# A change to a kernel

A Trainium2 kernel in raw Bass. Each change is traced through the code before it is run; then its result is given, and at the end why.

## The inputs

The reference program's inputs, by name, type and shape:

~~~text
x: float32 [16, 256, 256]
ctx_1024: float32 [16, 256, 256]
L0_attn_w_qkv: float32 [256, 768]
L0_attn_w_out: float32 [256, 256]
L0_xattn_igate_kernel: float32 [768, 4]
L0_xattn_igate_bias: float32 [4]
L0_xattn_fgate_kernel: float32 [768, 4]
L0_xattn_fgate_bias: float32 [4]
L0_xattn_outnorm_scale: float32 [256]
L0_ffn_centroids: float32 [16, 256]
L0_ffn_expert_biases: float32 [16]
L0_ffn_Wr: float32 [16, 256, 256]
L0_ffn_br: float32 [16, 256]
L0_ffn_Ws: float32 [2, 256, 256]
L0_ffn_bs: float32 [2, 256]
~~~

## The kernel

This version passes the check below. Parts that the changes do not touch are left out, as marked.

~~~python
import concourse.bass as bass
from concourse import mybir
from contextlib import ExitStack
from collections import namedtuple
B, T, C = 16, 256, 256
NT = T // 128
CH = C // 128
NHA, DA = 16, C // 16
NP = NHA // 2
NHX, DX = 4, C // 4
NE, NS = 16, 2
WS = 64.0
NEG = -1e30
PB = 4
JOBS = 6
Seq = namedtuple("Seq", "n half par")
LAGS = 6
def decoder_layer(nc, x, ctx, w_qkv, w_out, igk, igb, fgk, fgb, onorm, centT, ebias, WrT, br, WsT, bs, rope_cos, rope_sin, out):
    f32, f16, bf16, u32 = mybir.dt.float32, mybir.dt.float16, mybir.dt.bfloat16, mybir.dt.uint32
    ALU, ACT, AX = mybir.AluOpType, mybir.ActivationFunctionType, mybir.AxisListType
    stack = ExitStack()
    with stack:
        def sb(name, shape, dt=f32):
            return stack.enter_context(nc.sbuf_tensor(name, shape, dt))
        def sem(name):
            return stack.enter_context(nc.semaphore(name))
        ident = sb("ident", [128, 128])
        ident16 = sb("ident16", [128, 128], f16)
# ... lines 29 to 50 left out
        cent_l = sb("cent_l", [128, CH, NE], f16)
        ebias_bc = sb("ebias_bc", [128, NE])
        ball = sb("ball", [NE + NS, C])
        estage = sb("estage", [128, 2, CH, C])
        ew_h = sb("ew_h", [128, CH, NE + 1, C], f16)
        ew_l = sb("ew_l", [128, CH, NE + 1, C], f16)
        xin = [sb(f"xin{i}", [128, NT, C]) for i in range(2)]
        p_stats = sb("p_stats", [128, NT, 6])
        p_mv = sb("p_mv", [128, NT, 2])
# ... lines 60 to 68 left out
        kst = sb("kst", [128, NT, NHA, 64], f16)
        qT = [sb(f"qT{i}", [128, NP, T], f16) for i in range(2)]
        kT = [sb(f"kT{i}", [128, NP, T], f16) for i in range(2)]
        v17 = [sb(f"v17_{i}", [128, NT, NHA, DA + 1]) for i in range(2)]
        xres = [sb(f"xres{i}", [128, NT, C]) for i in range(2)]
        qmT = sb("qmT", [128, NP, T], f16)
        probs = [sb(f"probs{j}", [128, 1024]) for j in range(PB)]
        rec = sb("rec", [128, NT, NHA])
        o_n = sb("o_n", [128, NT, C])
        oT_h = sb("oT_h", [128, NT, CH, 128], f16)
# ... lines 79 to 136 left out
        acc = sb("acc", [128, NT, 2, C])
        fin = [sb(f"fin{i}", [128, NT, C]) for i in range(2)]
        ring = [stack.enter_context(nc.psum_tensor(f"ring{i}", [128, 1024], f32)) for i in range(2)]
        proj = stack.enter_context(nc.psum_tensor("proj", [128, 512], f32))
        tp = stack.enter_context(nc.psum_tensor("tp", [128, 512], f32))
        obank = stack.enter_context(nc.psum_tensor("obank", [128, 512], f32))
        rbank = stack.enter_context(nc.psum_tensor("rbank", [128, 512], f32))
        tp16 = tp[:, :].bitcast(f16).rearrange("p (a q) -> p a q", a=NP)
        w_in, pool_ready, w_hi, w_lo, g_sum, zeros_in = map(sem, ("w_in", "pool_ready", "w_hi", "w_lo", "g_sum", "zeros_in"))
        misc_in, dve_held, pe_held, pool_held, dve_g, pool_g = map(sem, ("misc_in", "dve_held", "pe_held", "pool_held", "dve_g", "pool_g"))
        x_in, xres_in, ctx_in = ([sem(f"{n}{i}") for i in range(2)] for n in ("x_in", "xres_in", "ctx_in"))
        names = ("p_var p_rstd p_xn p_xT p_xh p_xl p_qk p_roped p_rot p_hi p_lo p_tr p_te p_vp p_vev dve_p pool_p "
                 "s_done m_done q_rt q_rte t_done e_done k_done av_done n_done o_t o_h o_l w_done x1_done dve_q "
                 "c_cp r_var r_rstd r_xn r_tr r_th r_tl r_g r_ga r_sc r_at r_ac r_mb r_e r_em r_qk r_c r_h r_hn "
                 "r_gv r_gr r_n x2_done dve_r act_r pool_r").split()
        (p_var, p_rstd, p_xn, p_xT, p_xh, p_xl, p_qk, p_roped, p_rot, p_hi, p_lo, p_tr, p_te, p_vp, p_vev, dve_p, pool_p,
         s_done, m_done, q_rt, q_rte, t_done, e_done, k_done, av_done, n_done, o_t, o_h, o_l, w_done, x1_done, dve_q,
         c_cp, r_var, r_rstd, r_xn, r_tr, r_th, r_tl, r_g, r_ga, r_sc, r_at, r_ac, r_mb, r_e, r_em, r_qk, r_c, r_h, r_hn,
         r_gv, r_gr, r_n, x2_done, dve_r, act_r, pool_r) = map(sem, names)
        e_in = [sem("e_in0"), sem("e_in1")]
        e_ws, e_hi, e_lo = map(sem, ("e_ws", "e_hi", "e_lo"))
        (f_var, f_rstd, f_u, f_xu, f_ut, f_uh, f_ul, f_rt, f_lg, f_sh, f_ex, f_g, f_gt, f_gte, f_base, f_quad, f_comb, f_fin,
         f_baseread, dve_f, pool_f) = map(sem, ("f_var f_rstd f_u f_xu f_ut f_uh f_ul f_rt f_lg f_sh f_ex f_g f_gt f_gte "
                                                "f_base f_quad f_comb f_fin f_baseread dve_f pool_f").split())
        out_sent = [sem("out_sent0"), sem("out_sent1")]
        def wait(eng, s, value):
            if not isinstance(value, int) or value > 0:
                eng.wait_ge(s, value)
        def held(eng, s):
            eng.sem_inc(s, 1)
        def pipeline(body, engine, lags=LAGS, peel=6):
            def step(i):
                return [Seq(i - d, (i - d) // 2, (i - d) % 2) if 0 <= i - d < B else None for d in range(lags)]
            for i in range(peel):
                body(step(i))
            with engine.Fori(peel // 2, B // 2) as it:
                for u in range(2):
                    body([Seq(it * 2 + (u - d), it + (u - d) // 2, (u - d) % 2) for d in range(lags)])
            for i in range(B, B + lags - 1):
                body(step(i))
        USES = {
# ... lines 178 to 192 left out
        def bank_free(pe, bank, name, seqs):
            uses = USES[bank]
            at = [u[0] for u in uses].index(name)
            now = next(s.n + d for d, s in enumerate(seqs) if s is not None)
            for back in range(1, len(uses) + 1):
                _, lag, s, per, count = uses[(at - back) % len(uses)]
                n = now - lag - int(at < back)
                if not isinstance(n, int) or 0 <= n < B:
                    wait(pe, s, n * per + count)
                    return
        block = stack.enter_context(nc.Block())
        x_v = x.rearrange("b (t p) c -> b p t c", p=128)
        ctx_v = ctx.rearrange("b (t p) c -> b p t c", p=128)
        out_v = out.rearrange("b (t p) c -> b p t c", p=128)
        EXPERTS = NE + NS
        @block.sync
        def _(sp):
            sp.dma_start(xin[0][:], x_v[0]).then_inc(x_in[0], 16)
            sp.dma_start(wstage[:], w_qkv.rearrange("(c p) n -> p c n", p=128)).then_inc(w_in, 16)
            sp.dma_start(cos_t[:], rope_cos).then_inc(w_in, 16)
            sp.dma_start(sin_t[:], rope_sin).then_inc(w_in, 16)
            sp.dma_start(wostage[:], w_out.rearrange("(c p) n -> p c n", p=128)).then_inc(w_in, 16)
            sp.dma_start(gstage[:, 0], igk.rearrange("(c p) n -> p c n", p=128)).then_inc(w_in, 16)
            sp.dma_start(gstage[:, 1], fgk.rearrange("(c p) n -> p c n", p=128)).then_inc(w_in, 16)
            sp.dma_start(cent32[:], centT.rearrange("(c p) n -> p c n", p=128)).then_inc(w_in, 16)
            sp.wait_ge(zeros_in, 1)
            sp.dma_start(gbias[0:NHX, :], igb.rearrange("(h a) -> h a", a=1)).then_inc(misc_in, 16)
            sp.dma_start(gbias[32:32 + NHX, :], fgb.rearrange("(h a) -> h a", a=1)).then_inc(misc_in, 16)
            sp.dma_start(onorm_bc[:], onorm.partition_broadcast(128)).then_inc(misc_in, 16)
            sp.dma_start(ebias_bc[:], ebias.partition_broadcast(128)).then_inc(misc_in, 16)
            sp.dma_start(ball[0:NE, :], br).then_inc(misc_in, 16)
            sp.dma_start(ball[NE:NE + NS, :], bs).then_inc(misc_in, 16)
            def expert(k):
                if k >= 2:
                    sp.wait_ge(e_lo, k - 1)
                src = WrT[:, k] if k < NE else WsT[:, k - NE]
                sp.dma_start(estage[:, k % 2], src.rearrange("(c p) o -> p c o", p=128)).then_inc(e_in[k % 2], 16)
            sent = [0]
            def body(seqs):
                b = seqs[7]
                if b:
                    sp.wait_ge(f_fin, 2 * b.n + 2)
                    sp.dma_start(out_v[b.n], fin[b.par][:]).then_inc(out_sent[b.par], 16)
                b = seqs[0]
                if b and not (isinstance(b.n, int) and b.n == 0):
                    wait(sp, p_xn, b.n - 1)
                    sp.dma_start(xin[b.par][:], x_v[b.n]).then_inc(x_in[b.par], 16)
                b = seqs[2]
                if b:
                    wait(sp, x1_done, 2 * (b.n - 1))
                    sp.dma_start(xres[b.par][:], x_v[b.n]).then_inc(xres_in[b.par], 16)
                b = seqs[3]
                if b:
                    wait(sp, r_tr, b.n - 1)
                    wait(sp, c_cp, b.n - 1)
                    sp.dma_start(ctx_t[b.par][:], ctx_v[b.n]).then_inc(ctx_in[b.par], 16)
                if seqs[0] and isinstance(seqs[0].n, int):
                    for _ in range(4):
                        if sent[0] < EXPERTS:
                            expert(sent[0])
                            sent[0] += 1
            pipeline(body, nc.sync, lags=8, peel=8)
            for i in range(2):
                sp.wait_ge(out_sent[i], 16 * (B // 2))
        @block.gpsimd
        def _(pool):
# ... lines 259 to 276 left out
            g.memset(kst[:], 0.0)
            for i in range(2):
                g.memset(qst[i][:], 0.0)
                g.memset(v17[i][:], 1.0)
                g.memset(ctx65[i][:], 1.0)
            g.iota(iota16[:], pattern=[[1, NE]], base=0, channel_multiplier=0,
                   allow_small_or_imprecise_dtypes=True).then_inc(zeros_in, 1)
            pool.wait_ge(zeros_in, 3)
            g.memset(kst[:, :, :, 3 * DA:3 * DA + 1], 1.0)
            g.tensor_copy(ident16[:], ident[:])
# ... lines 287 to 296 left out
            def p_rstd_step(b):
                rstd(p_rs[:], p_ve[:], p_mv[:, :, 1], NT, 1e-5, p_var, b.n + 1,
                     lambda i: link(i, pool_p, b, 1, "p"), p_rstd)
# ... lines 300 to 302 left out
            def mask_probs(b, j):
                pool.wait_ge(e_done, JOBS * b.n + j + 1)
                held(pool, pool_held)
                if j < 2:
                    view = probs[j % PB][:, :].rearrange("p (a q) -> p a q", q=128)
                    pattern = [[0, 8], [1, 128]]
                else:
                    view = probs[j % PB][:, :].rearrange("p (a k q) -> p a k q", k=2, q=128)[:, :, 1, :]
                    pattern = [[0, 4], [1, 128]]
                g.affine_select(out=view, in_=view, compare_op=ALU.is_ge, fill=0.0, base=0, pattern=pattern,
                                channel_multiplier=-1).then_inc(k_done, 1)
            def ctx_copy(b):
                pool.wait_ge(ctx_in[b.par], 16 * (b.half + 1))
                wait(pool, r_h, 2 * (b.n - 1))
                held(pool, pool_held)
                for t in range(NT):
                    last = g.tensor_copy(ctx65[b.par][:, t, :, 0:DX], ctx_t[b.par][:, t].rearrange("p (h d) -> p h d", h=NHX))
                last.then_inc(c_cp, 1)
# ... lines 321 to 340 left out
            def f_sum(b):
                pool.wait_ge(f_u, b.n + 1)
                wait(pool, f_fin, 2 * (b.n - 1))
                g.tensor_tensor(xu[b.par][:], u_t[:], x2[:], ALU.add).then_inc(f_xu, 1)
            split = [0]
            def split_expert(k):
                if k == NE:
                    return split_shared()
                pool.wait_ge(e_in[k % 2], 16 * (k // 2 + 1))
                w, hi, lo = estage[:, k % 2], ew_h[:, :, k], ew_l[:, :, k]
                g.tensor_scalar(w, w, WS, None, ALU.mult).then_inc(e_ws, 1)
                pool.wait_ge(e_ws, k + 1)
                g.tensor_copy(hi, w).then_inc(e_hi, 1)
                pool.wait_ge(e_hi, k + 1)
                g.tensor_tensor(lo, w, hi, ALU.subtract).then_inc(e_lo, 1)
            def split_shared():
                for i in range(2):
                    pool.wait_ge(e_in[i], 16 * (NE // 2 + 1))
                w, hi, lo = estage[:, 0], ew_h[:, :, NE], ew_l[:, :, NE]
                g.tensor_tensor(w, w, estage[:, 1], ALU.add).then_inc(e_ws, 1)
                pool.wait_ge(e_ws, NE + 1)
                g.tensor_scalar(w, w, WS, None, ALU.mult).then_inc(e_ws, 1)
                pool.wait_ge(e_ws, NE + 2)
                g.tensor_copy(hi, w).then_inc(e_hi, 1)
                pool.wait_ge(e_hi, NE + 1)
                g.tensor_tensor(lo, w, hi, ALU.subtract).then_inc(e_lo, 1)
            def some_experts(count):
                for _ in range(count):
                    if split[0] <= NE:
                        split_expert(split[0])
                        split[0] += 1
            pool.wait_ge(misc_in, 96)
            def body(seqs):
                l0, l1, l2, l3, l4, l5 = seqs
                if l0: p_rstd_step(l0)
                if l3: r_rstd_step(l3)
                if l2: mask_probs(l2, 5)
                if l3: ctx_copy(l3)
                if l4: h_rstd_step(l4)
                if l1: mask_probs(l1, 0)
                if l4: finish_r(l4)
                if l1: mask_probs(l1, 1)
                if l4: f_rstd_step(l4)
                if l3: mask_E(l3)
                if l1: mask_probs(l1, 2)
                if l4: f_sum(l4)
                if l1: mask_probs(l1, 3)
                if l1: mask_probs(l1, 4)
                if l0 and isinstance(l0.n, int): some_experts(4)
            pipeline(body, nc.gpsimd)
        @block.scalar
        def _(act):
# ... lines 393 to 403 left out
            a.activation(wo_h[:], wostage[:], ACT.Copy, scale=WS)
            a.activation(gw_h[:], gsum[:], ACT.Copy, scale=WS)
            a.activation(cent_h[:], cent32[:], ACT.Copy, scale=WS).then_inc(w_hi, 1)
            def xT_hi(b):
                act.wait_ge(p_xT, b.n + 1)
                wait(act, p_vp, 2 * b.n)
                a.activation(xT_h[:].rearrange("p c q -> p (c q)"), tp[:], ACT.Copy).then_inc(p_xh, 1)
            def high_parts(b, t):
                act.wait_ge(p_rot, 2 * b.n + t + 1)
                wait(act, q_rt, 2 * (b.n - 2) + t + 1)
                wait(act, p_tr, 4 * (b.n - 1) + 2 * t + 2)
                q_to = qst[b.par][:, t].rearrange("p h (a s) -> p h a s", a=2)[:, :, :, 0:DA]
                k_to = kst[:, t, :, 0:2 * DA].rearrange("p h (a s) -> p h a s", a=2)
                a.activation(q_to, rot[:, 0].unsqueeze(2).broadcast_to([128, NHA, 2, DA]), ACT.Copy)
                a.activation(k_to, rot[:, 1].unsqueeze(2).broadcast_to([128, NHA, 2, DA]), ACT.Copy).then_inc(p_hi, 1)
            def transposed(b, n):
                t, is_k = divmod(n, 2)
                act.wait_ge(p_tr, 4 * b.n + n + 1)
                wait(act, t_done if is_k else s_done, JOBS * (b.n - 1))
                dst = (kT if is_k else qT)[b.par]
                a.activation(dst[:, :, bass.ts(t, 128)], tp16, ACT.Copy).then_inc(p_te, 1)
            def v_out(b, t):
                act.wait_ge(p_vp, 2 * b.n + t + 1)
                wait(act, av_done, JOBS * (b.n - 1))
                a.activation(v17[b.par][:, t, :, 0:DA], proj[:, 0:C].rearrange("p (h d) -> p h d", h=NHA), ACT.Copy,
                             scale=1.0 / WS).then_inc(p_vev, 1)
            def retransposed(b, t):
                act.wait_ge(q_rt, 2 * b.n + t + 1)
                wait(act, t_done, JOBS * (b.n - 1) + (2 if t == 0 else JOBS))
                a.activation(qmT[:, :, bass.ts(t, 128)], tp16, ACT.Copy).then_inc(q_rte, 1)
            def exp_job(b, j):
                act.wait_ge(t_done, JOBS * b.n + j + 1)
                wait(act, av_done, JOBS * b.n + j - PB + 1 if j >= PB else JOBS * (b.n - 1) + (j + PB if j + PB < JOBS else j) + 1)
                a.activation(probs[j % PB][:], ring[1][:], ACT.Exp, scale=DA ** -0.5).then_inc(e_done, 1)
            def oT_hi(b, t):
                act.wait_ge(o_t, 2 * b.n + t + 1)
                wait(act, w_done, 2 * (b.n - 1) + t + 1)
                a.activation(oT_h[:, t].rearrange("p c q -> p (c q)"), tp[:, 0:C], ACT.Copy).then_inc(o_h, 1)
            def tr_hi(b):
                act.wait_ge(r_tr, b.n + 1)
# ... lines 444 to 475 left out
            def gT_out(b):
                act.wait_ge(f_gt, b.n + 1)
                wait(act, f_base, 2 * b.n)
                a.activation(gT[:], rbank[0:NE + NS, 128:128 + T].rearrange("p (t q) -> p t q", t=NT), ACT.Copy).then_inc(f_gte, 1)
            def body(seqs):
                l0, l1, l2, l3, l4, l5 = seqs
                if l2: exp_job(l2, 5)
                if l5: gT_out(l5)
                if l0: xT_hi(l0)
                if l3: tr_hi(l3)
                if l1: retransposed(l1, 0)
                if l1: exp_job(l1, 0)
                if l2: oT_hi(l2, 0)
                if l0: high_parts(l0, 0)
                if l0: v_out(l0, 0)
                if l3: gate_acts(l3)
                if l1: exp_job(l1, 1)
                if l0: transposed(l0, 0)
                if l2: oT_hi(l2, 1)
                if l0: high_parts(l0, 1)
                if l3: columns(l3)
                if l3: decay(l3)
                if l0: transposed(l0, 1)
                if l1: retransposed(l1, 1)
                if l0: v_out(l0, 1)
                if l1: exp_job(l1, 2)
                if l0: transposed(l0, 2)
                if l4: uT_hi(l4)
                if l1: exp_job(l1, 3)
                if l0: transposed(l0, 3)
                if l4: softmax_exp(l4)
                if l1: exp_job(l1, 4)
            pipeline(body, nc.scalar)
        @block.vector
        def _(dve):
            v = nc.vector
# ... lines 512 to 535 left out
                for t in range(NT):
                    ins = v.bn_aggr(mv[:, t], stats[:, t])
                ins.then_inc(done, 1)
            def p_stats_step(b):
                dve.wait_ge(x_in[b.par], 16 * (b.half + 1))
                ln_stats(xin[b.par], p_stats, p_mv, dve_p, b, 3, "p", p_var)
            def normalize(dst, src, mv, rs, done):
                for t in range(NT):
                    last = v.tensor_scalar(dst[:, t], src[:, t], mv[:, t, 0:1], rs[:, t:t + 1], ALU.subtract, ALU.mult)
                last.then_inc(done, 1)
            def p_norm(b):
                dve.wait_ge(p_rstd, b.n + 1)
                wait(dve, p_xT, b.n)
                normalize(p_xn_t, xin[b.par], p_mv, p_rs, p_xn)
# ... lines 550 to 553 left out
            def p_rope(b, t):
                dve.wait_ge(p_qk, 2 * b.n + t + 1)
                qk = proj[:].rearrange("p (h i two) -> p h i two", h=2 * NHA, two=2)
                def table(tab):
                    return tab[:, t].rearrange("p (i two) -> p i two", two=2).unsqueeze(1).broadcast_to([128, 2 * NHA, DA // 2, 2])
                shape = "p (h i two) -> p h i two"
                v.tensor_tensor(rope_a[:].rearrange(shape, h=2 * NHA, two=2), qk, table(cos_t), ALU.mult)
                v.tensor_tensor(rope_b[:].rearrange(shape, h=2 * NHA, two=2), qk[:, :, :, ::-1], table(sin_t),
                                ALU.mult).then_inc(p_roped, 1)
                dve.wait_ge(p_roped, 2 * b.n + t + 1)
                v.tensor_tensor(rot[:].rearrange("p s h d -> p (s h d)"), rope_a[:], rope_b[:], ALU.add).then_inc(p_rot, 1)
            def p_low(b, t):
                dve.wait_ge(p_hi, 2 * b.n + t + 1)
                v.tensor_tensor(qst[b.par][:, t, :, DA:2 * DA], rot[:, 0], qst[b.par][:, t, :, 0:DA], ALU.subtract)
                v.tensor_tensor(kst[:, t, :, 2 * DA:3 * DA], rot[:, 1], kst[:, t, :, 0:DA], ALU.subtract).then_inc(p_lo, 1)
            def max_job(b, j):
                dve.wait_ge(s_done, JOBS * b.n + j + 1)
                src = ring[1]
                if j < 2:
                    t, pairs, keys = 0, slice(4 * j, 4 * j + 4), 128
                else:
                    t, pairs, keys = 1, slice(2 * (j - 2), 2 * (j - 2) + 2), T
                to = qst[b.par][:, t].rearrange("p (k r) s -> p r k s", r=2)[:, :, pairs, 3 * DA]
                v.tensor_reduce(to, src[:].rearrange("p (r k q) -> p r k q", r=2, q=keys), axis=AX.X, op=ALU.max,
                                negate=True).then_inc(m_done, 1)
            def o_norm(b, t):
                dve.wait_ge(av_done, JOBS * b.n + (2 if t == 0 else JOBS))
                wait(dve, o_t, 2 * (b.n - 1) + t + 1)
                o = obank[:, 0:NHA * (DA + 1)].rearrange("p (h d) -> p h d", h=NHA)
                link(v.reciprocal(rec[:, t], o[:, :, DA]), dve_q, b, 2, "q")
                v.tensor_tensor(o_n[:, t].rearrange("p (h d) -> p h d", h=NHA), o[:, :, 0:DA],
                                rec[:, t].unsqueeze(2).broadcast_to([128, NHA, DA]), ALU.mult).then_inc(n_done, 1)
            def oT_lo(b, t):
                dve.wait_ge(o_h, 2 * b.n + t + 1)
                v.tensor_tensor(oT_l[:, t].rearrange("p c q -> p (c q)"), tp[:, 0:C], oT_h[:, t].rearrange("p c q -> p (c q)"),
                                ALU.subtract).then_inc(o_l, 1)
            def residual(b, t):
                if t == 0:
                    dve.wait_ge(xres_in[b.par], 16 * (b.half + 1))
                    wait(dve, x2_done, b.n - 1)
                dve.wait_ge(w_done, 2 * b.n + t + 1)
                v.scalar_tensor_tensor(x1[b.par][:, t], proj[:, 0:C], 1.0 / WS, xres[b.par][:, t], ALU.mult,
                                       ALU.add).then_inc(x1_done, 1)
# ... lines 597 to 615 left out
            def weigh(b, c):
                if c == 0:
                    dve.wait_ge(r_em, b.n + 1)
                    wait(dve, r_h, 2 * b.n)
                dve.wait_ge(r_qk, 2 * b.n + c + 1)
                src = ring[1][:].rearrange("p (r q) -> p r q", r=2)[:, :, 0:384]
                v.scalar_tensor_tensor(C_t[:, 2 * c:2 * c + 2], src, DX ** -0.5, E_t[:, 2 * c:2 * c + 2], ALU.mult,
                                       ALU.mult).then_inc(r_c, 1)
            def h_scale(b, t):
                dve.wait_ge(r_h, 2 * b.n + t + 1)
                H = rbank[:, 0:NHX * (DX + 1)].rearrange("p (h d) -> p h d", h=NHX)
                link(v.scalar_tensor_tensor(nre[:, t], H[:, :, DX], -1.0, emd[:, t], ALU.mult, ALU.max), dve_r, b, KR, "h")
                link(v.tensor_tensor(nrm[:, t], H[:, :, DX], nre[:, t], ALU.max), dve_r, b, KR, "h")
                link(v.tensor_scalar(nre[:, t], nrm[:, t], 1e-6, None, ALU.add), dve_r, b, KR, "h")
                link(v.reciprocal(nrr[:, t], nre[:, t]), dve_r, b, KR, "h")
                v.tensor_tensor(hh[:, t], H[:, :, 0:DX], nrr[:, t].unsqueeze(2).broadcast_to([128, NHX, DX]),
                                ALU.mult).then_inc(r_hn, 1)
# ... lines 633 to 648 left out
            KG = 1 + 4
            KR = 8 + 2
# ... lines 651 to 700 left out
            KF = 1 + 1 + 8
            def combine(b, q):
                t, quad = divmod(q, 4)
                if q == 0:
                    dve.wait_ge(f_g, b.n + 1)
                    dve.wait_ge(f_xu, b.n + 1)
                if quad == 0:
                    wait(dve, f_fin, 2 * (b.n - 1) + t + 1)
                dve.wait_ge(f_quad, 8 * b.n + q + 1)
                src = ring[0][:].rearrange("p (e c) -> p e c", e=4)
                for k in range(4):
                    e = 4 * quad + k
                    to, g = acc[:, t, k % 2], gsc[b.par][:, t, e:e + 1]
                    if e == 1:
                        ins = v.tensor_scalar(to, src[:, k], g, None, ALU.mult)
                    else:
                        if e >= 2:
                            dve.wait_ge(f_comb, 32 * b.n + 16 * t + e - 1)
                        ins = v.scalar_tensor_tensor(to, src[:, k], g, xu[b.par][:, t] if e == 0 else to, ALU.mult, ALU.add)
                    ins.then_inc(f_comb, 1)
            def add_base(b, t):
                dve.wait_ge(f_base, 2 * b.n + t + 1)
                dve.wait_ge(f_comb, 32 * b.n + 16 * t + 16)
                v.scalar_tensor_tensor(acc[:, t, 0], proj[:, 0:C], 0.5 / WS, acc[:, t, 0], ALU.mult, ALU.add).then_inc(f_baseread, 1)
            def close(b, t):
                dve.wait_ge(f_baseread, 2 * b.n + t + 1)
                if t == 0:
                    wait(dve, out_sent[b.par], 16 * b.half)
                v.tensor_tensor(fin[b.par][:, t], acc[:, t, 0], acc[:, t, 1], ALU.add).then_inc(f_fin, 1)
            def body(seqs):
                l0, l1, l2, l3, l4, l5 = seqs
                if l0: p_stats_step(l0)
                if l3: r_stats_step(l3)
                if l1: max_job(l1, 2)
                if l0: p_norm(l0)
                if l5: combine(l5, 0)
                if l3: r_norm(l3)
                if l1: max_job(l1, 3)
                if l4: h_scale(l4, 0)
                if l0: p_xlo(l0)
                if l5: combine(l5, 1)
                if l3: tr_lo(l3)
                if l4: h_scale(l4, 1)
                if l1: max_job(l1, 4)
                if l4: h_stats_step(l4)
                if l0: p_rope(l0, 0)
                if l2: o_norm(l2, 1)
                if l5: combine(l5, 2)
                if l4: h_norm(l4)
                if l1: max_job(l1, 5)
                if l2: oT_lo(l2, 0)
                if l0: p_low(l0, 0)
                if l5: combine(l5, 3)
                if l3: scans(l3)
                if l0: p_rope(l0, 1)
                if l4: f_stats_step(l4)
                if l2: oT_lo(l2, 1)
                if l5: combine(l5, 4)
                if l4: f_norm(l4)
                if l0: p_low(l0, 1)
                if l1: o_norm(l1, 0)
                if l3: weigh(l3, 0)
                if l5: combine(l5, 5)
                if l5: add_base(l5, 0)
                if l2: residual(l2, 0)
                if l4: uT_lo(l4)
                if l0: max_job(l0, 0)
                if l5: close(l5, 0)
                if l5: combine(l5, 6)
                if l4: logits(l4)
                if l3: weigh(l3, 1)
                if l5: combine(l5, 7)
                if l4: top_two(l4)
                if l5: add_base(l5, 1)
                if l2: residual(l2, 1)
                if l0: max_job(l0, 1)
                if l5: close(l5, 1)
            pipeline(body, nc.vector)
        @block.tensor
        def _(pe):
            m = nc.tensor
            def split_product(dst, pieces, skip=False):
                for k, (lhsT, rhs) in enumerate(pieces):
                    last = m.matmul(dst, lhsT, rhs, start=k == 0, stop=k == len(pieces) - 1)
                return last
# ... lines 786 to 826 left out
            def scoresT(b, j):
# ... lines 828 to 836 left out
                for k, pair in enumerate(pairs):
                    for kt in range(t + 1):
                        for r in range(2):
                            rows = slice(64 * r, 64 * r + 64)
                            last = m.matmul(out4[:, r, k, kt], kT[b.par][rows, pair, bass.ts(kt, 128)],
                                            qmT[rows, pair, bass.ts(t, 128)], start=True, stop=True)
                last.then_inc(t_done, 1)
            def values(b, j):
                if j in (0, 2):
                    bank_free(pe, "obank", "o0" if j == 0 else "o1", cur[0])
                    pe.wait_ge(p_vev, 2 * b.n + (1 if j == 0 else 2))
                pe.wait_ge(k_done, JOBS * b.n + j + 1)
                o = obank[:, 0:NHA * (DA + 1)].rearrange("p (h d) -> p h d", h=NHA)
                t = 0 if j < 2 else 1
                pairs = range(4 * j, 4 * j + 4) if j < 2 else range(2 * (j - 2), 2 * (j - 2) + 2)
                pr = probs[j % PB][:].rearrange("p (r k a q) -> p r k a q", r=2, k=len(pairs), q=128)
                for r in range(2):
                    for k, pair in enumerate(pairs):
                        head = 2 * pair + r
                        for kt in range(t + 1):
                            last = m.matmul(o[:, head], pr[:, r, k, kt], v17[b.par][:, kt, head], start=kt == 0, stop=kt == t)
                last.then_inc(av_done, 1)
            def oT(b, t):
                pe.wait_ge(n_done, 2 * b.n + t + 1)
                for c in range(CH):
                    last = m.transpose(tp[:, bass.ts(c, 128)], o_n[:, t, bass.ts(c, 128)], ident[:])
                last.then_inc(o_t, 1)
            def project_out(b, t):
                pe.wait_ge(o_l, 2 * b.n + t + 1)
# ... lines 866 to 910 left out
            def xvalues(b, t):
# ... lines 912 to 915 left out
                H = rbank[:, 0:NHX * (DX + 1)].rearrange("p (h d) -> p h d", h=NHX)
# ... lines 917 to 934 left out
            QK, V = slice(0, 2 * C), slice(2 * C, 3 * C)
# ... lines 936 to 955 left out
                last.then_inc(f_gt, 1)
            def base(b, t):
                pe.wait_ge(f_gte, b.n + 1)
                pieces = split_u(b, t, lambda c: ew_h[:, c, NE], lambda c: ew_l[:, c, NE])
                split_product(proj[:, 0:C], pieces + [(gT[:, t], ball[:])]).then_inc(f_base, 1)
            def quad(b, q):
                bank_free(pe, "ring0", f"c{q}", cur[0])
                if isinstance(b.n, int) and b.n == 0 and q == 0:
                    pe.wait_ge(e_lo, NE + 1)
                t, k = divmod(q, 4)
                for half in range(2):
                    es = slice(4 * k + 2 * half, 4 * k + 2 * half + 2)
# ... lines 968 to 1028 left out
def kernel(**inputs):
# ... lines 1030 to 1032 left out
    def lay(a):
        return np.ascontiguousarray(a)
# ... lines 1035 to 1037 left out
    sin = np.repeat(np.sin(ang), 2, axis=1) / WS * np.tile([-1.0, 1.0], DA // 2)
# ... lines 1039 to 1051 left out
    args = [nc.dram_tensor(f"in_{k}", a.shape, mybir.dt.from_np(a.dtype), kind="ExternalInput").ap() for k, a in arrays.items()]
    args.append(nc.dram_tensor("out_y", (B, T, C), mybir.dt.float32, kind="ExternalOutput").ap())
# ... lines 1054 to 1057 left out
~~~

## The check

Each version is built for the chip and then run in the instruction-level simulator with its race detector on. The run must end, and the outputs must be finite and agree with the reference within bounds. A version can fail by a data race, a semaphore race, a deadlock, NaN or inf, wrong values, a read of memory that it has not written, or a refusal by the build. The simulator fills memory that was never written with NaN and refuses most reads of bytes that still belong to an earlier tile.

## Change 1, to the kernel above

~~~diff
--- before.py
+++ after.py
@@ -11,7 +11,7 @@
 NE, NS = 16, 2
 WS = 64.0
 NEG = -1e30
-PB = 4
+PB = 3
 JOBS = 6
 Seq = namedtuple("Seq", "n half par")
 LAGS = 6
@@ -22,6 +22,7 @@
     with stack:
         def sb(name, shape, dt=f32):
             return stack.enter_context(nc.sbuf_tensor(name, shape, dt))
+        EB = 4
         def sem(name):
             return stack.enter_context(nc.semaphore(name))
         ident = sb("ident", [128, 128])
@@ -51,7 +52,7 @@
         cent_l = sb("cent_l", [128, CH, NE], f16)
         ebias_bc = sb("ebias_bc", [128, NE])
         ball = sb("ball", [NE + NS, C])
-        estage = sb("estage", [128, 2, CH, C])
+        estage = sb("estage", [128, EB, CH, C])
         ew_h = sb("ew_h", [128, CH, NE + 1, C], f16)
         ew_l = sb("ew_l", [128, CH, NE + 1, C], f16)
         xin = [sb(f"xin{i}", [128, NT, C]) for i in range(2)]
@@ -69,10 +70,13 @@
         kst = sb("kst", [128, NT, NHA, 64], f16)
         qT = [sb(f"qT{i}", [128, NP, T], f16) for i in range(2)]
         kT = [sb(f"kT{i}", [128, NP, T], f16) for i in range(2)]
-        v17 = [sb(f"v17_{i}", [128, NT, NHA, DA + 1]) for i in range(2)]
+        v17_h = [sb(f"v17_h{i}", [128, NT, NHA, DA + 1], f16) for i in range(2)]
+        v17_l = [sb(f"v17_l{i}", [128, NT, NHA, DA + 1], f16) for i in range(2)]
         xres = [sb(f"xres{i}", [128, NT, C]) for i in range(2)]
         qmT = sb("qmT", [128, NP, T], f16)
-        probs = [sb(f"probs{j}", [128, 1024]) for j in range(PB)]
+        probs = [sb(f"probs{i}", [128, 1024]) for i in range(2)]
+        probs_h = [sb(f"probs_h{i}", [128, 1024], f16) for i in range(PB)]
+        probs_l = [sb(f"probs_l{i}", [128, 1024], f16) for i in range(PB)]
         rec = sb("rec", [128, NT, NHA])
         o_n = sb("o_n", [128, NT, C])
         oT_h = sb("oT_h", [128, NT, CH, 128], f16)
@@ -145,16 +149,16 @@
         w_in, pool_ready, w_hi, w_lo, g_sum, zeros_in = map(sem, ("w_in", "pool_ready", "w_hi", "w_lo", "g_sum", "zeros_in"))
         misc_in, dve_held, pe_held, pool_held, dve_g, pool_g = map(sem, ("misc_in", "dve_held", "pe_held", "pool_held", "dve_g", "pool_g"))
         x_in, xres_in, ctx_in = ([sem(f"{n}{i}") for i in range(2)] for n in ("x_in", "xres_in", "ctx_in"))
-        names = ("p_var p_rstd p_xn p_xT p_xh p_xl p_qk p_roped p_rot p_hi p_lo p_tr p_te p_vp p_vev dve_p pool_p "
-                 "s_done m_done q_rt q_rte t_done e_done k_done av_done n_done o_t o_h o_l w_done x1_done dve_q "
+        names = ("p_var p_rstd p_xn p_xT p_xh p_xl p_qk p_roped p_rot p_hi p_lo p_tr p_te p_vp p_vh p_vev dve_p pool_p "
+                 "s_done m_done q_rt q_rte t_done e_done k_done ph_done pl_done av_done n_done o_t o_h o_l w_done x1_done dve_q "
                  "c_cp r_var r_rstd r_xn r_tr r_th r_tl r_g r_ga r_sc r_at r_ac r_mb r_e r_em r_qk r_c r_h r_hn "
                  "r_gv r_gr r_n x2_done dve_r act_r pool_r").split()
-        (p_var, p_rstd, p_xn, p_xT, p_xh, p_xl, p_qk, p_roped, p_rot, p_hi, p_lo, p_tr, p_te, p_vp, p_vev, dve_p, pool_p,
-         s_done, m_done, q_rt, q_rte, t_done, e_done, k_done, av_done, n_done, o_t, o_h, o_l, w_done, x1_done, dve_q,
+        (p_var, p_rstd, p_xn, p_xT, p_xh, p_xl, p_qk, p_roped, p_rot, p_hi, p_lo, p_tr, p_te, p_vp, p_vh, p_vev, dve_p, pool_p,
+         s_done, m_done, q_rt, q_rte, t_done, e_done, k_done, ph_done, pl_done, av_done, n_done, o_t, o_h, o_l, w_done, x1_done, dve_q,
          c_cp, r_var, r_rstd, r_xn, r_tr, r_th, r_tl, r_g, r_ga, r_sc, r_at, r_ac, r_mb, r_e, r_em, r_qk, r_c, r_h, r_hn,
          r_gv, r_gr, r_n, x2_done, dve_r, act_r, pool_r) = map(sem, names)
-        e_in = [sem("e_in0"), sem("e_in1")]
-        e_ws, e_hi, e_lo = map(sem, ("e_ws", "e_hi", "e_lo"))
+        e_in = [sem(f"e_in{i}") for i in range(EB)]
+        e_sum, e_hi, e_lo = map(sem, ("e_sum", "e_hi", "e_lo"))
         (f_var, f_rstd, f_u, f_xu, f_ut, f_uh, f_ul, f_rt, f_lg, f_sh, f_ex, f_g, f_gt, f_gte, f_base, f_quad, f_comb, f_fin,
          f_baseread, dve_f, pool_f) = map(sem, ("f_var f_rstd f_u f_xu f_ut f_uh f_ul f_rt f_lg f_sh f_ex f_g f_gt f_gte "
                                                 "f_base f_quad f_comb f_fin f_baseread dve_f pool_f").split())
@@ -200,6 +204,9 @@
                 if not isinstance(n, int) or 0 <= n < B:
                     wait(pe, s, n * per + count)
                     return
+        def experts_of(seqs, count):
+            first = EB * (seqs[0].n - 1) if seqs[0] and isinstance(seqs[0].n, int) else count
+            return [k for k in range(first, first + EB) if 0 <= k < count]
         block = stack.enter_context(nc.Block())
         x_v = x.rearrange("b (t p) c -> b p t c", p=128)
         ctx_v = ctx.rearrange("b (t p) c -> b p t c", p=128)
@@ -223,11 +230,10 @@
             sp.dma_start(ball[0:NE, :], br).then_inc(misc_in, 16)
             sp.dma_start(ball[NE:NE + NS, :], bs).then_inc(misc_in, 16)
             def expert(k):
-                if k >= 2:
-                    sp.wait_ge(e_lo, k - 1)
+                if k >= EB:
+                    sp.wait_ge(e_lo, k - EB + 1)
                 src = WrT[:, k] if k < NE else WsT[:, k - NE]
-                sp.dma_start(estage[:, k % 2], src.rearrange("(c p) o -> p c o", p=128)).then_inc(e_in[k % 2], 16)
-            sent = [0]
+                sp.dma_start(estage[:, k % EB], src.rearrange("(c p) o -> p c o", p=128)).then_inc(e_in[k % EB], 16)
             def body(seqs):
                 b = seqs[7]
                 if b:
@@ -246,11 +252,8 @@
                     wait(sp, r_tr, b.n - 1)
                     wait(sp, c_cp, b.n - 1)
                     sp.dma_start(ctx_t[b.par][:], ctx_v[b.n]).then_inc(ctx_in[b.par], 16)
-                if seqs[0] and isinstance(seqs[0].n, int):
-                    for _ in range(4):
-                        if sent[0] < EXPERTS:
-                            expert(sent[0])
-                            sent[0] += 1
+                for k in experts_of(seqs, EXPERTS):
+                    expert(k)
             pipeline(body, nc.sync, lags=8, peel=8)
             for i in range(2):
                 sp.wait_ge(out_sent[i], 16 * (B // 2))
@@ -277,7 +280,8 @@
             g.memset(kst[:], 0.0)
             for i in range(2):
                 g.memset(qst[i][:], 0.0)
-                g.memset(v17[i][:], 1.0)
+                g.memset(v17_h[i][:], WS)
+                g.memset(v17_l[i][:], 0.0)
                 g.memset(ctx65[i][:], 1.0)
             g.iota(iota16[:], pattern=[[1, NE]], base=0, channel_multiplier=0,
                    allow_small_or_imprecise_dtypes=True).then_inc(zeros_in, 1)
@@ -304,13 +308,16 @@
                 pool.wait_ge(e_done, JOBS * b.n + j + 1)
                 held(pool, pool_held)
                 if j < 2:
-                    view = probs[j % PB][:, :].rearrange("p (a q) -> p a q", q=128)
+                    view = probs[j % 2][:, :].rearrange("p (a q) -> p a q", q=128)
                     pattern = [[0, 8], [1, 128]]
                 else:
-                    view = probs[j % PB][:, :].rearrange("p (a k q) -> p a k q", k=2, q=128)[:, :, 1, :]
+                    view = probs[j % 2][:, :].rearrange("p (a k q) -> p a k q", k=2, q=128)[:, :, 1, :]
                     pattern = [[0, 4], [1, 128]]
                 g.affine_select(out=view, in_=view, compare_op=ALU.is_ge, fill=0.0, base=0, pattern=pattern,
                                 channel_multiplier=-1).then_inc(k_done, 1)
+            def probs_low(b, j):
+                pool.wait_ge(ph_done, JOBS * b.n + j + 1)
+                g.tensor_tensor(probs_l[j % PB][:], probs[j % 2][:], probs_h[j % PB][:], ALU.subtract).then_inc(pl_done, 1)
             def ctx_copy(b):
                 pool.wait_ge(ctx_in[b.par], 16 * (b.half + 1))
                 wait(pool, r_h, 2 * (b.n - 1))
@@ -342,51 +349,29 @@
                 pool.wait_ge(f_u, b.n + 1)
                 wait(pool, f_fin, 2 * (b.n - 1))
                 g.tensor_tensor(xu[b.par][:], u_t[:], x2[:], ALU.add).then_inc(f_xu, 1)
-            split = [0]
-            def split_expert(k):
-                if k == NE:
-                    return split_shared()
-                pool.wait_ge(e_in[k % 2], 16 * (k // 2 + 1))
-                w, hi, lo = estage[:, k % 2], ew_h[:, :, k], ew_l[:, :, k]
-                g.tensor_scalar(w, w, WS, None, ALU.mult).then_inc(e_ws, 1)
-                pool.wait_ge(e_ws, k + 1)
-                g.tensor_copy(hi, w).then_inc(e_hi, 1)
-                pool.wait_ge(e_hi, k + 1)
-                g.tensor_tensor(lo, w, hi, ALU.subtract).then_inc(e_lo, 1)
-            def split_shared():
-                for i in range(2):
-                    pool.wait_ge(e_in[i], 16 * (NE // 2 + 1))
-                w, hi, lo = estage[:, 0], ew_h[:, :, NE], ew_l[:, :, NE]
-                g.tensor_tensor(w, w, estage[:, 1], ALU.add).then_inc(e_ws, 1)
-                pool.wait_ge(e_ws, NE + 1)
-                g.tensor_scalar(w, w, WS, None, ALU.mult).then_inc(e_ws, 1)
-                pool.wait_ge(e_ws, NE + 2)
-                g.tensor_copy(hi, w).then_inc(e_hi, 1)
-                pool.wait_ge(e_hi, NE + 1)
-                g.tensor_tensor(lo, w, hi, ALU.subtract).then_inc(e_lo, 1)
-            def some_experts(count):
-                for _ in range(count):
-                    if split[0] <= NE:
-                        split_expert(split[0])
-                        split[0] += 1
             pool.wait_ge(misc_in, 96)
             def body(seqs):
                 l0, l1, l2, l3, l4, l5 = seqs
                 if l0: p_rstd_step(l0)
                 if l3: r_rstd_step(l3)
                 if l2: mask_probs(l2, 5)
+                if l2: probs_low(l2, 5)
                 if l3: ctx_copy(l3)
                 if l4: h_rstd_step(l4)
                 if l1: mask_probs(l1, 0)
                 if l4: finish_r(l4)
+                if l1: probs_low(l1, 0)
                 if l1: mask_probs(l1, 1)
+                if l1: probs_low(l1, 1)
                 if l4: f_rstd_step(l4)
                 if l3: mask_E(l3)
                 if l1: mask_probs(l1, 2)
+                if l1: probs_low(l1, 2)
                 if l4: f_sum(l4)
                 if l1: mask_probs(l1, 3)
+                if l1: probs_low(l1, 3)
                 if l1: mask_probs(l1, 4)
-                if l0 and isinstance(l0.n, int): some_experts(4)
+                if l1: probs_low(l1, 4)
             pipeline(body, nc.gpsimd)
         @block.scalar
         def _(act):
@@ -404,6 +389,13 @@
             a.activation(wo_h[:], wostage[:], ACT.Copy, scale=WS)
             a.activation(gw_h[:], gsum[:], ACT.Copy, scale=WS)
             a.activation(cent_h[:], cent32[:], ACT.Copy, scale=WS).then_inc(w_hi, 1)
+            def expert_hi(seqs, place):
+                for k in experts_of(seqs, NE + 1)[place:place + 1]:
+                    if k < NE:
+                        act.wait_ge(e_in[k % EB], 16 * (k // EB + 1))
+                    else:
+                        act.wait_ge(e_sum, 1)
+                    a.activation(ew_h[:, :, k], estage[:, k % EB], ACT.Copy, scale=WS).then_inc(e_hi, 1)
             def xT_hi(b):
                 act.wait_ge(p_xT, b.n + 1)
                 wait(act, p_vp, 2 * b.n)
@@ -425,16 +417,20 @@
             def v_out(b, t):
                 act.wait_ge(p_vp, 2 * b.n + t + 1)
                 wait(act, av_done, JOBS * (b.n - 1))
-                a.activation(v17[b.par][:, t, :, 0:DA], proj[:, 0:C].rearrange("p (h d) -> p h d", h=NHA), ACT.Copy,
-                             scale=1.0 / WS).then_inc(p_vev, 1)
+                a.activation(v17_h[b.par][:, t, :, 0:DA], proj[:, 0:C].rearrange("p (h d) -> p h d", h=NHA),
+                             ACT.Copy).then_inc(p_vh, 1)
             def retransposed(b, t):
                 act.wait_ge(q_rt, 2 * b.n + t + 1)
                 wait(act, t_done, JOBS * (b.n - 1) + (2 if t == 0 else JOBS))
                 a.activation(qmT[:, :, bass.ts(t, 128)], tp16, ACT.Copy).then_inc(q_rte, 1)
             def exp_job(b, j):
                 act.wait_ge(t_done, JOBS * b.n + j + 1)
-                wait(act, av_done, JOBS * b.n + j - PB + 1 if j >= PB else JOBS * (b.n - 1) + (j + PB if j + PB < JOBS else j) + 1)
-                a.activation(probs[j % PB][:], ring[1][:], ACT.Exp, scale=DA ** -0.5).then_inc(e_done, 1)
+                wait(act, pl_done, JOBS * b.n + j - 1)
+                a.activation(probs[j % 2][:], ring[1][:], ACT.Exp, scale=DA ** -0.5).then_inc(e_done, 1)
+            def probs_high(b, j):
+                act.wait_ge(k_done, JOBS * b.n + j + 1)
+                wait(act, av_done, JOBS * b.n + j - PB + 1)
+                a.activation(probs_h[j % PB][:], probs[j % 2][:], ACT.Copy).then_inc(ph_done, 1)
             def oT_hi(b, t):
                 act.wait_ge(o_t, 2 * b.n + t + 1)
                 wait(act, w_done, 2 * (b.n - 1) + t + 1)
@@ -482,29 +478,39 @@
                 if l2: exp_job(l2, 5)
                 if l5: gT_out(l5)
                 if l0: xT_hi(l0)
+                if l2: probs_high(l2, 5)
+                expert_hi(seqs, 0)
                 if l3: tr_hi(l3)
                 if l1: retransposed(l1, 0)
                 if l1: exp_job(l1, 0)
                 if l2: oT_hi(l2, 0)
                 if l0: high_parts(l0, 0)
+                if l1: probs_high(l1, 0)
                 if l0: v_out(l0, 0)
                 if l3: gate_acts(l3)
+                expert_hi(seqs, 1)
                 if l1: exp_job(l1, 1)
                 if l0: transposed(l0, 0)
                 if l2: oT_hi(l2, 1)
+                if l1: probs_high(l1, 1)
                 if l0: high_parts(l0, 1)
                 if l3: columns(l3)
                 if l3: decay(l3)
                 if l0: transposed(l0, 1)
                 if l1: retransposed(l1, 1)
                 if l0: v_out(l0, 1)
+                expert_hi(seqs, 2)
                 if l1: exp_job(l1, 2)
                 if l0: transposed(l0, 2)
+                if l1: probs_high(l1, 2)
                 if l4: uT_hi(l4)
                 if l1: exp_job(l1, 3)
                 if l0: transposed(l0, 3)
+                if l1: probs_high(l1, 3)
                 if l4: softmax_exp(l4)
+                expert_hi(seqs, 3)
                 if l1: exp_job(l1, 4)
+                if l1: probs_high(l1, 4)
             pipeline(body, nc.scalar)
         @block.vector
         def _(dve):
@@ -536,9 +542,15 @@
                 for t in range(NT):
                     ins = v.bn_aggr(mv[:, t], stats[:, t])
                 ins.then_inc(done, 1)
-            def p_stats_step(b):
-                dve.wait_ge(x_in[b.par], 16 * (b.half + 1))
-                ln_stats(xin[b.par], p_stats, p_mv, dve_p, b, 3, "p", p_var)
+            def expert_lo(seqs, place):
+                for k in experts_of(seqs, NE + 1)[place:place + 1]:
+                    w = estage[:, k % EB]
+                    if k == NE:
+                        for i in (k, k + 1):
+                            dve.wait_ge(e_in[i % EB], 16 * (i // EB + 1))
+                        v.tensor_tensor(w, w, estage[:, (k + 1) % EB], ALU.add).then_inc(e_sum, 1)
+                    dve.wait_ge(e_hi, k + 1)
+                    v.scalar_tensor_tensor(ew_l[:, :, k], w, WS, ew_h[:, :, k], ALU.mult, ALU.subtract).then_inc(e_lo, 1)
             def normalize(dst, src, mv, rs, done):
                 for t in range(NT):
                     last = v.tensor_scalar(dst[:, t], src[:, t], mv[:, t, 0:1], rs[:, t:t + 1], ALU.subtract, ALU.mult)
@@ -566,6 +578,10 @@
                 dve.wait_ge(p_hi, 2 * b.n + t + 1)
                 v.tensor_tensor(qst[b.par][:, t, :, DA:2 * DA], rot[:, 0], qst[b.par][:, t, :, 0:DA], ALU.subtract)
                 v.tensor_tensor(kst[:, t, :, 2 * DA:3 * DA], rot[:, 1], kst[:, t, :, 0:DA], ALU.subtract).then_inc(p_lo, 1)
+            def v_low(b, t):
+                dve.wait_ge(p_vh, 2 * b.n + t + 1)
+                v.tensor_tensor(v17_l[b.par][:, t, :, 0:DA], proj[:, 0:C].rearrange("p (h d) -> p h d", h=NHA),
+                                v17_h[b.par][:, t, :, 0:DA], ALU.subtract).then_inc(p_vev, 1)
             def max_job(b, j):
                 dve.wait_ge(s_done, JOBS * b.n + j + 1)
                 src = ring[1]
@@ -714,13 +730,15 @@
                     if e == 1:
                         ins = v.tensor_scalar(to, src[:, k], g, None, ALU.mult)
                     else:
-                        if e >= 2:
+                        if t == 1 and e == 12:
+                            dve.wait_ge(f_baseread, 2 * b.n + 2)
+                        elif e >= 2:
                             dve.wait_ge(f_comb, 32 * b.n + 16 * t + e - 1)
                         ins = v.scalar_tensor_tensor(to, src[:, k], g, xu[b.par][:, t] if e == 0 else to, ALU.mult, ALU.add)
                     ins.then_inc(f_comb, 1)
             def add_base(b, t):
                 dve.wait_ge(f_base, 2 * b.n + t + 1)
-                dve.wait_ge(f_comb, 32 * b.n + 16 * t + 16)
+                dve.wait_ge(f_comb, 32 * b.n + (16 if t == 0 else 28))
                 v.scalar_tensor_tensor(acc[:, t, 0], proj[:, 0:C], 0.5 / WS, acc[:, t, 0], ALU.mult, ALU.add).then_inc(f_baseread, 1)
             def close(b, t):
                 dve.wait_ge(f_baseread, 2 * b.n + t + 1)
@@ -739,41 +757,47 @@
                 if l4: h_scale(l4, 0)
                 if l0: p_xlo(l0)
                 if l5: combine(l5, 1)
+                expert_lo(seqs, 0)
                 if l3: tr_lo(l3)
                 if l4: h_scale(l4, 1)
                 if l1: max_job(l1, 4)
+                if l5: combine(l5, 2)
+                if l0: p_rope(l0, 0)
                 if l4: h_stats_step(l4)
-                if l0: p_rope(l0, 0)
                 if l2: o_norm(l2, 1)
-                if l5: combine(l5, 2)
+                if l1: max_job(l1, 5)
                 if l4: h_norm(l4)
-                if l1: max_job(l1, 5)
                 if l2: oT_lo(l2, 0)
                 if l0: p_low(l0, 0)
+                if l0: v_low(l0, 0)
                 if l5: combine(l5, 3)
                 if l3: scans(l3)
+                expert_lo(seqs, 1)
                 if l0: p_rope(l0, 1)
                 if l4: f_stats_step(l4)
                 if l2: oT_lo(l2, 1)
                 if l5: combine(l5, 4)
                 if l4: f_norm(l4)
                 if l0: p_low(l0, 1)
+                if l0: v_low(l0, 1)
+                if l5: add_base(l5, 0)
+                if l3: weigh(l3, 0)
+                if l2: residual(l2, 0)
                 if l1: o_norm(l1, 0)
-                if l3: weigh(l3, 0)
                 if l5: combine(l5, 5)
-                if l5: add_base(l5, 0)
-                if l2: residual(l2, 0)
+                expert_lo(seqs, 2)
                 if l4: uT_lo(l4)
                 if l0: max_job(l0, 0)
                 if l5: close(l5, 0)
                 if l5: combine(l5, 6)
+                if l3: weigh(l3, 1)
                 if l4: logits(l4)
-                if l3: weigh(l3, 1)
+                if l5: add_base(l5, 1)
                 if l5: combine(l5, 7)
-                if l4: top_two(l4)
-                if l5: add_base(l5, 1)
                 if l2: residual(l2, 1)
                 if l0: max_job(l0, 1)
+                if l4: top_two(l4)
+                expert_lo(seqs, 3)
                 if l5: close(l5, 1)
             pipeline(body, nc.vector)
         @block.tensor
@@ -845,16 +869,20 @@
                 if j in (0, 2):
                     bank_free(pe, "obank", "o0" if j == 0 else "o1", cur[0])
                     pe.wait_ge(p_vev, 2 * b.n + (1 if j == 0 else 2))
-                pe.wait_ge(k_done, JOBS * b.n + j + 1)
+                pe.wait_ge(pl_done, JOBS * b.n + j + 1)
                 o = obank[:, 0:NHA * (DA + 1)].rearrange("p (h d) -> p h d", h=NHA)
                 t = 0 if j < 2 else 1
                 pairs = range(4 * j, 4 * j + 4) if j < 2 else range(2 * (j - 2), 2 * (j - 2) + 2)
-                pr = probs[j % PB][:].rearrange("p (r k a q) -> p r k a q", r=2, k=len(pairs), q=128)
+                ph, pl = (x[j % PB][:].rearrange("p (r k a q) -> p r k a q", r=2, k=len(pairs), q=128) for x in (probs_h, probs_l))
+                vh, vl = v17_h[b.par], v17_l[b.par]
                 for r in range(2):
                     for k, pair in enumerate(pairs):
                         head = 2 * pair + r
+                        pieces = []
                         for kt in range(t + 1):
-                            last = m.matmul(o[:, head], pr[:, r, k, kt], v17[b.par][:, kt, head], start=kt == 0, stop=kt == t)
+                            hi, lo = ph[:, r, k, kt], pl[:, r, k, kt]
+                            pieces += [(hi, vh[:, kt, head]), (hi, vl[:, kt, head]), (lo, vh[:, kt, head])]
+                        last = split_product(o[:, head], pieces)
                 last.then_inc(av_done, 1)
             def oT(b, t):
                 pe.wait_ge(n_done, 2 * b.n + t + 1)
@@ -956,12 +984,14 @@
                 last.then_inc(f_gt, 1)
             def base(b, t):
                 pe.wait_ge(f_gte, b.n + 1)
+                if isinstance(b.n, int) and b.n == 0 and t == 0:
+                    pe.wait_ge(e_lo, NE + 1)
                 pieces = split_u(b, t, lambda c: ew_h[:, c, NE], lambda c: ew_l[:, c, NE])
                 split_product(proj[:, 0:C], pieces + [(gT[:, t], ball[:])]).then_inc(f_base, 1)
             def quad(b, q):
                 bank_free(pe, "ring0", f"c{q}", cur[0])
                 if isinstance(b.n, int) and b.n == 0 and q == 0:
-                    pe.wait_ge(e_lo, NE + 1)
+                    pe.wait_ge(e_lo, NE)
                 t, k = divmod(q, 4)
                 for half in range(2):
                     es = slice(4 * k + 2 * half, 4 * k + 2 * half + 2)
~~~

### Trace

1. The diff, in order.
 - `PB` 4→3 and new `EB = 4`; `estage` gets 4 slots.
 - `v17` splits into `v17_h`/`v17_l` (f16). `probs` drops to two f32 buffers, plus three `probs_h` and three `probs_l`.
 - Semaphores `p_vh`, `ph_done`, `pl_done`, `e_sum` and four `e_in` come in; `e_ws` goes.
 - `experts_of` is added, and `expert` on sync uses `EB`.
 - GpSimd: new memsets, `mask_probs` on `j % 2`, `probs_low`; the expert split is removed.
 - Scalar: `expert_hi`, `v_out` into `v17_h`, `exp_job`, `probs_high`, body order.
 - Vector: `expert_lo` stands where `p_stats_step` stood; `v_low`; new waits in `combine` and `add_base`; body order.
 - Tensor: `values` takes three products per key tile; `base` waits `e_lo >= 17`, `quad` waits 16.

2. Are the expert slots safe? `experts_of` gives nothing at n=0 (first = -4), 0–3 at n=1, 12–15 at n=4, and 16 (plus 17 on sync) at n=5. In the loop n is not an int, so first = count and the list is empty; in the drain `seqs[0]` is None. Sync's `expert(4)` waits `e_lo >= 1`, that is, expert 0's low part, which follows its high part through `dve.wait_ge(e_hi, k + 1)`. `expert(17)` waits `e_lo >= 14`, which covers expert 13, the earlier user of slot 1. Closed.

3. The shared expert: vector waits `e_in[0] >= 80` and `e_in[1] >= 80`. Slot 0 carries experts 0, 4, 8, 12, 16, five transfers, and slot 1 carries 1, 5, 9, 13, 17, also five. The sum increments `e_sum`; scalar waits for it, and its `e_hi` reaches 17 before vector reads `w` again. The `e_sum`→`e_hi` chain closes that read.

4. Probability buffers. `exp_job(b, j)` waits `pl_done >= 6n + j - 1`, so job 6n+j-2, the earlier user of `probs[j % 2]`, is finished; 6 is even, so the slot carries over between sequences. `probs_high` waits `av_done >= 6n + j - 2`, so job 6n+j-3 has been multiplied; 6 is a multiple of 3. `probs_low` writes the same slot only after `ph_done` for its own job. `values` waits `pl_done`, which implies `ph_done`. Mask and high part are ordered by `k_done`. Closed.

5. Values: `v_low` waits `p_vh`, whose activation waited `av_done >= 6(n-1)`. The ones column is `WS` in `v17_h` and 0 in `v17_l`, and the values keep their factor `WS` from `proj`, so `o_norm` cancels it. The `proj` release entries are in left-out lines and are not guessed at.

6. Operand legality. `probs_low` on GpSimd reads and writes SBUF only. `v_low` has one PSUM input, within the Trainium skill's PSUM page, which allows VectorE at most one tensor input from PSUM. `values` uses f16 on both sides.

7. Space: `estage` grows from 4096 to 8192 bytes per partition. `v17` stays at 4352 bytes in all. The probabilities go from 16384 to 8192 + 12288 = 20480. The growth is 8192 bytes, and the total cannot be formed from the printed lines.

8. The `combine` chain for t=1. `add_base(b, 1)` now waits `f_comb >= 32n + 28`, so e=0..11 are done. `combine(l5, 7)` follows with e=12, which waits `f_baseread >= 2n + 2`. e=13 waits 32n+28, e=14 waits 32n+29, e=15 waits 32n+30. Those waits cover e=12 and e=13 only.

9. Who orders e=14 and e=15 before `close(b, 1)`? It reads `acc[:, 1, 0]` and `acc[:, 1, 1]`, and its only wait there is `dve.wait_ge(f_baseread, 2 * b.n + t + 1)`. That count is met by `add_base(l5, 1)`, which now stands before `combine(l5, 7)`. The old order had `add_base` wait `f_comb >= 32n + 32`, which is gone.

10. In a middle trip `top_two(l4)` stands in between; its body is left out, so it may order them. At i=20 only l5 (n=15) is present: `residual`, `max_job` and `top_two` are skipped, and `expert_lo` has nothing. `combine(l5, 7)` is followed directly by `close(l5, 1)`. The Trainium skill's VectorE page says the DRAIN does not make a same-engine read-after-write safe without a semaphore. So this is an unordered read of `acc`, if the program gets built.

11. The removed block on vector: the hunk deletes all three lines from `def p_stats_step(b):` through `ln_stats(xin[b.par], p_stats, p_mv, dve_p, b, 3, "p", p_var)` and puts `expert_lo` there. Is the function still called or redefined? The body begins `if l0: p_stats_step(l0)`, above the first body hunk, and stays. No added line defines the name. Offsets from hunk to hunk (+6, +12, +16, +18) agree with the line counts, so no other change is hidden.

12. A second definition among the left-out vector lines would be needed to save the call; nothing printed points to one. At the first peeled step, i=0, l0 is `Seq(0, 0, 0)`, which is truthy, so the vector block calls an undefined name while the program is being built. The `x_in` wait and the only printed producer of `p_stats`, `p_mv` and `p_var` for this stage go with it.

13. Weighing. The missing `p_stats_step` is met while the instructions are generated, on every schedule, before any simulation. The unordered `acc` read in the last drain step would be a data race in a version that did build, so it ranks second. Deadlock from the new engine orders cannot be judged, since the tensor body is left out. The forecast is that the build fails on the undefined name.

Verdict before the run: the build refuses it (chance of passing: 3 in 100).

### Result

The version failed with a data race.

~~~text
RaceCondition: Single-core race (core 0)
READ(acc) without proper synchronization with prior op WRITE(acc) which is DVE instruction #2201, but this READ is only synchronized with DVE instructions through #2200.
Prior Instruction I-4499 : DVE TensorScalarPtr wait:S[f_comb]>=509 out=[dt.float32@acc_set+512:[[1024, 128], [1, 256]]] in=[dt.float32@ring0_set+512:[[1024, 128], [1, 256]], dt.float32@gsc1_set+30:[[32, 128], [1, 1]], dt.float32@acc_set+512:[[1024, 128], [1, 256]]] op0=AluOpType.mult reverse0=False op1=AluOpType.add reverse1=False apply_transpose=False is_tensor_scalar_addr=False is_scalar_tensor_tensor=True is_tensor_tensor_scan=False negate_second_output=False  update:S[f_comb]++1
Current Instruction I-4503 : DVE TensorTensor wait:S[f_baseread]>=32 out=[dt.float32@fin1_set+256:[[512, 128], [1, 256]]] in=[dt.float32@acc_set+512:[[1024, 128], [1, 256]], dt.float32@acc_set+768:[[1024, 128], [1, 256]]] op=AluOpType.add  update:S[f_fin]++1
~~~

## Trying a fix

Steps 9 and 10 found this. `f_comb>=509` is 480+16+14-1, so #2201 is e=14 of n=15, t=1. `close` waits only `f_baseread>=32`; e=15's wait of 510 reaches e=13, #2200. Before its read, `close(b, 1)` needs `f_comb >= 32n + 32`, covering e=14 and e=15.

~~~diff
--- before.py
+++ after.py
@@ -745,4 +745,6 @@
                 if t == 0:
                     wait(dve, out_sent[b.par], 16 * b.half)
+                else:
+                    dve.wait_ge(f_comb, 32 * b.n + 32)
                 v.tensor_tensor(fin[b.par][:, t], acc[:, t, 0], acc[:, t, 1], ALU.add).then_inc(f_fin, 1)
             def body(seqs):
~~~

At n=15 the new wait is 512, the last count of the sequence, so both `acc` halves are finished before `close` reads them. All 32 increments precede `close(b, 1)` on vector, so the wait cannot deadlock or meet an uncounted increment. The t=0 half is already covered through `add_base(b, 0)`. No space is added. The race was met in the last drain step, so little scheduling remains unseen; the comparison of values is the main remaining risk. Chance of passing: 90 in 100.

The patched version passed the check.

The pass confirms that `f_comb >= 32n + 32` before the t=1 sum removes the reported race; the patched version was not run on a chip. It cures the fault: both last writes to `acc` are counted before the read, and t=0 gets no extra wait. The early place of `add_base(l5, 1)` is kept; `close(b, 1)` gives up only its freedom to start before e=14 and e=15 are finished. No other printed place needs the same mend.

## Why change 1 failed

The deciding rule is the Trainium skill's on VectorE: DRAIN does not make a same-engine read-after-write safe, so `close` needs a wait that covers the last write of each `acc` half. Before the change, `add_base(l5, 1)` stood after `combine(l5, 7)` and waited for 32n+32, which protected `close` through `f_baseread`.

On a chip. The skill's measured stale cases differ in form: one intervening op removed them, and e=15 intervenes for e=14; e=15 itself stands directly before `close`, but `close` reads the whole span and the measured copy only its tail. So harm to `close` on a chip is unclear; not run.

The trace in hindsight. Steps 8 to 10 found the race, down to n=15 and the exact waits. Step 13 went wrong by ranking it second behind step 12's claim that "the vector block calls an undefined name while the program is being built". Step 12 took the absence of a printed definition for proof, though the vector block has unprinted lines, and step 11's matching offsets show only that no further edit is hidden. The message refutes it: the program was built and ran as far as `close` for n=15. The patched version keeps the same call, adds no definition and passes, so that second fault does not exist. Step 13's forecast that the build fails falls with it.

The printed code already gave a complete failure in the last drain step, a finding that needed no unseen line and deserved first place.

To carry over. When a reordering moves an accumulation step ahead of the last terms, recheck every later reader that relied on that step's semaphore to imply the whole sum, and try the drain trips where the neighbouring calls vanish. Rank a race followed fully in printed lines above a missing name that unprinted lines could define.
